# Attention row-maximum pass: two key chunks of one query tile folded into one group through the score ring, with the group schedule and semaphore counts renumbered

A Trainium2 kernel in raw Bass, reviewed for correctness before it was run.

## The reference

~~~python
import numpy as np
import jax
import jax.numpy as jnp
def _softmax(x, axis=-1):
    return jax.nn.softmax(x, axis=axis)
def _gelu(x):
    return jax.nn.gelu(x, approximate=True)
def _silu(x):
    return jax.nn.silu(x)
def _sigmoid(x):
    return jax.nn.sigmoid(x)
def _layernorm(x, axis=-1, eps=1e-05):
    m = jnp.mean(x, axis=axis, keepdims=True)
    v = jnp.var(x, axis=axis, keepdims=True)
    return (x - m) / jnp.sqrt(v + eps)
def _scatter_add(tgt, idx, src, axis=0):
    return tgt.at[idx].add(src)
def _segment_sum(src, seg, n):
    return jax.ops.segment_sum(src, seg, n)
kernel_name = 'mk_adaln_d1_jaxref_r4_0b277d'
def setup_inputs(seed: int=0):
    np.random.seed(seed)
    _w = jnp.asarray
    def _L0_attn_setup():
        import jax, jax.numpy as jnp
        import numpy as np
        DIM = 256
        NUM_HEADS = 16
        HEAD_DIM = DIM // NUM_HEADS
        key = jax.random.key(seed)
        ks = jax.random.split(key, 10)
        B, T, D = (2, 512, DIM)
        s = 1.0 / np.sqrt(D)
        inp = {'x': jax.random.normal(ks[0], (B, T, D), dtype=jnp.float32), 'W_q': jax.random.normal(ks[1], (D, D), dtype=jnp.float32) * s, 'b_q': jnp.zeros((D,), dtype=jnp.float32), 'W_k': jax.random.normal(ks[2], (D, D), dtype=jnp.float32) * s, 'b_k': jnp.zeros((D,), dtype=jnp.float32), 'W_v': jax.random.normal(ks[3], (D, D), dtype=jnp.float32) * s, 'b_v': jnp.zeros((D,), dtype=jnp.float32), 'W_o': jax.random.normal(ks[4], (D, D), dtype=jnp.float32) * s, 'b_o': jnp.zeros((D,), dtype=jnp.float32), 'W_s': jax.random.normal(ks[5], (D, D), dtype=jnp.float32) * s}
        return inp
    _L0_attn_in = _L0_attn_setup()
    def _L0_ffn_setup():
        import jax, jax.numpy as jnp
        import numpy as np
        B, S, HID, DFF, E, K = (4, 512, 256, 1024, 8, 512)
        key = jax.random.key(seed)
        ks = jax.random.split(key, 4)
        sc_h = 1.0 / np.sqrt(HID)
        sc_f = 1.0 / np.sqrt(DFF)
        return {'x': jax.random.normal(ks[0], (B, S, HID), jnp.float32), 'router_w': jax.random.normal(ks[1], (HID, E), jnp.float32) * sc_h, 'router_b': jnp.zeros((E,), jnp.float32), 'w1': jax.random.normal(ks[2], (E, HID, DFF), jnp.float32) * sc_h, 'b1': jnp.zeros((E, DFF), jnp.float32), 'w2': jax.random.normal(ks[3], (E, DFF, HID), jnp.float32) * sc_f, 'b2': jnp.zeros((E, HID), jnp.float32)}
    _L0_ffn_in = _L0_ffn_setup()
    _L0_c = _w((lambda *s: np.random.randn(*s).astype(np.float32) * 0.05)(2, 256))
    _L0_wmod = _w((lambda *s: np.random.randn(*s).astype(np.float32) * 0.05)(256, 6 * 256) * 256 ** (-0.5))
    _d = {'L0_attn_x': _L0_attn_in['x'], 'L0_attn_W_q': _L0_attn_in['W_q'], 'L0_attn_b_q': _L0_attn_in['b_q'], 'L0_attn_W_k': _L0_attn_in['W_k'], 'L0_attn_b_k': _L0_attn_in['b_k'], 'L0_attn_W_v': _L0_attn_in['W_v'], 'L0_attn_b_v': _L0_attn_in['b_v'], 'L0_attn_W_o': _L0_attn_in['W_o'], 'L0_attn_b_o': _L0_attn_in['b_o'], 'L0_attn_W_s': _L0_attn_in['W_s'], 'L0_ffn_router_w': _L0_ffn_in['router_w'], 'L0_ffn_router_b': _L0_ffn_in['router_b'], 'L0_ffn_w1': _L0_ffn_in['w1'], 'L0_ffn_b1': _L0_ffn_in['b1'], 'L0_ffn_w2': _L0_ffn_in['w2'], 'L0_ffn_b2': _L0_ffn_in['b2'], 'L0_c': _L0_c, 'L0_wmod': _L0_wmod}
    _x0 = _d['L0_attn_x']
    _d['L0_attn_x'] = jax.random.normal(jax.random.fold_in(jax.random.key(seed), 1), (2, 2048, 256), dtype=_x0.dtype)
    del _x0
    return _d
def reference(L0_attn_x, L0_attn_W_q, L0_attn_b_q, L0_attn_W_k, L0_attn_b_k, L0_attn_W_v, L0_attn_b_v, L0_attn_W_o, L0_attn_b_o, L0_attn_W_s, L0_ffn_router_w, L0_ffn_router_b, L0_ffn_w1, L0_ffn_b1, L0_ffn_w2, L0_ffn_b2, L0_c, L0_wmod):
    def _L0_attn_ref(x, W_q, b_q, W_k, b_k, W_v, b_v, W_o, b_o, W_s):
        import jax, jax.numpy as jnp
        import numpy as np
        DIM = 256
        NUM_HEADS = 16
        HEAD_DIM = DIM // NUM_HEADS
        B, T, D = x.shape
        H, Hd = (NUM_HEADS, HEAD_DIM)
        q = x @ W_q + b_q
        k = x @ W_k + b_k
        v = x @ W_v + b_v
        q = q @ W_s
        q = q.reshape(B, T, H, Hd).transpose(0, 2, 1, 3)
        k = k.reshape(B, T, H, Hd).transpose(0, 2, 1, 3)
        v = v.reshape(B, T, H, Hd).transpose(0, 2, 1, 3)
        scores = jnp.einsum('bhqd,bhkd->bhqk', q, k) / jnp.sqrt(jnp.float32(Hd))
        attn = jax.nn.softmax(scores, axis=-1)
        out = jnp.einsum('bhqk,bhkd->bhqd', attn, v)
        out = out.transpose(0, 2, 1, 3).reshape(B, T, D)
        return out @ W_o + b_o
    def _L0_ffn_ref(x, router_w, router_b, w1, b1, w2, b2):
        import jax, jax.numpy as jnp
        import numpy as np
        B, S, HID, DFF, E, K = (4, 512, 256, 1024, 8, 512)
        b, s, h = x.shape
        xf = x.reshape(-1, h)
        logits = xf @ router_w + router_b
        scores = jax.nn.softmax(logits, axis=-1)
        G, idx = jax.lax.top_k(scores.T, K)
        toks = xf[idx]
        h1 = jax.nn.relu(jnp.einsum('ekh,ehf->ekf', toks, w1) + b1[:, None, :])
        eo = jnp.einsum('ekf,efh->ekh', h1, w2) + b2[:, None, :]
        contrib = (eo * G[..., None]).reshape(-1, h)
        y = jnp.zeros_like(xf).at[idx.reshape(-1)].add(contrib)
        return y.reshape(b, s, h)
    x = L0_attn_x
    mod = (_silu(L0_c) @ L0_wmod).reshape(L0_c.shape[0], 6, 1, -1)
    sa, ca, ga, sb, cb, gb = (mod[:, 0], mod[:, 1], mod[:, 2], mod[:, 3], mod[:, 4], mod[:, 5])
    ga = (2 * (ga >= 0) - 1) * jnp.maximum(jnp.abs(ga), 0.25)
    gb = (2 * (gb >= 0) - 1) * jnp.maximum(jnp.abs(gb), 0.25)
    h = _layernorm(x, axis=-1) * (1 + ca) + sa
    x = x + ga * _L0_attn_ref(h, L0_attn_W_q, L0_attn_b_q, L0_attn_W_k, L0_attn_b_k, L0_attn_W_v, L0_attn_b_v, L0_attn_W_o, L0_attn_b_o, L0_attn_W_s)
    h = _layernorm(x, axis=-1) * (1 + cb) + sb
    x = x + gb * _L0_ffn_ref(h, L0_ffn_router_w, L0_ffn_router_b, L0_ffn_w1, L0_ffn_b1, L0_ffn_w2, L0_ffn_b2)
    return x
_drawn_inputs = setup_inputs
def setup_inputs(seed=0):
    import zlib
    import numpy as np
    out = dict(_drawn_inputs(seed))
    spreads = {'L0_attn_b_q': (0.0, 0.8),
     'L0_attn_b_k': (0.0, 2.0),
     'L0_attn_b_v': (0.0, 0.275),
     'L0_attn_b_o': (0.0, 0.307),
     'L0_ffn_router_b': (0.0, 0.8),
     'L0_ffn_b1': (0.0, 0.8),
     'L0_ffn_b2': (0.0, 0.8)}
    factors = {'L0_attn_W_q': 3.173, 'L0_attn_W_k': 3.078, 'L0_attn_W_v': 2.971, 'L0_attn_W_s': 3.15}
    for name, (base, spread) in spreads.items():
        noise = np.random.default_rng([zlib.crc32(name.encode()), seed]).standard_normal(out[name].shape)
        drawn = base * np.exp(spread * noise) if base else spread * noise
        out[name] = jnp.asarray(drawn.astype(out[name].dtype))
    for name, factor in factors.items():
        out[name] = (out[name] * factor).astype(out[name].dtype)
    return out
~~~

## The kernel before

This version passed the check below.

Parts that the change does not touch are left out, as marked.

~~~python
from contextlib import ExitStack
import concourse.bass as bass
from concourse import mybir
F32 = mybir.dt.float32
BF16 = mybir.dt.bfloat16
F32R = mybir.dt.float32r
I32 = mybir.dt.int32
U32 = mybir.dt.uint32
ALU = mybir.AluOpType
ACT = mybir.ActivationFunctionType
AX = mybir.AxisListType
P = 128
NB = 2
T = 2048
D = 256
KD = D // P
H = 16
HD = D // H
G = NB * H
KT = T // P
NT = NB * KT
CH = 512
CT = CH // P
NCH = T // CH
EPS = 1e-5
SCALE = float(HD) ** -0.5
E = 8
FF = 1024
NF = FF // P
CAP = 512
CC = CAP // P
SPLIT = 3
SCORE_BANKS = 3
PIECES = 2
PAIRS_Q = (0, 0, 1)
PAIRS_K = (0, 1, 0)
KROWS = HD * len(PAIRS_Q)
MROWS = KROWS + PIECES
HALF = 64
NBUF = 3
PAD = 192
HALVES = 2
TH = T // HALVES
UNITS = G * HALVES
STEPS = UNITS * KT
STRIP = TH // 4
QT = TH // P
LEAD = 8
AHEAD = KT + LEAD
EARLY = 3
EARLY_GROUPS = 25
BLOCK = 3
DELAY = 2
UNIT_CHUNKS = 2 * KT
BLOCKS = -(-UNIT_CHUNKS // BLOCK)
FIRST_BLOCK = UNIT_CHUNKS - (BLOCKS - 1) * BLOCK
QB = CH // 4
PTS = 6
HG = D // HD // KD
DIGITS = (8, 7)
LOW_BITS = 2 * DIGITS[1]
HID_BUFS = 4
TAKEN = 2 * CAP
ROUNDS = sum(DIGITS)
GATHER_SPARE = 14
class Link:
    def __init__(self, engine, sem):
        self.engine, self.sem = engine, sem
        self.base, self.round, self.per, self.n = 0, 0, 0, 0
    def loop(self, reg, per):
        self.base += self.n
        self.round, self.per, self.n = reg, per, 0
    def end(self, rounds):
        assert self.n == self.per, (self.n, self.per)
        self.base += rounds * self.per
# ... lines 76 to 80 left out
def adaln_moe_block(nc, x, w_q, b_q, w_k, b_k, w_v, b_v, w_o, b_o, w_s, router_w, router_b,
                    w1, b1, w2, b2, c, w_mod, out):
    ctx = ExitStack()
    with ctx:
        ctx.enter_context(nc.allow_non_contiguous_dma("small columns of biases"))
        def sb(name, shape, dt=F32):
            return ctx.enter_context(nc.sbuf_tensor(name, shape, dt))
        def sem(name):
            return ctx.enter_context(nc.semaphore(name))
        q_parts = nc.dram_tensor("q_parts", (PIECES, D, NB * T + PAD), F32, kind="Internal").ap()
        k_parts = nc.dram_tensor("k_parts", (PIECES, D, NB * T + PAD), F32, kind="Internal").ap()
        m_dram = nc.dram_tensor("m_rows", (UNITS, PIECES, 2, CH), F32, kind="Internal").ap()
        r_dram = nc.dram_tensor("inverse_sums", (G // HG * HALVES, HG, TH), F32, kind="Internal").ap()
        o_dram = nc.dram_tensor("o_rows", (UNITS, P, STRIP), F32, kind="Internal").ap()
        h2_dram = nc.dram_tensor("h2_rows", (NB * T, D), F32, kind="Internal").ap()
        ps = ctx.enter_context(nc.psum_tensor("ps", [P, 8 * 512], F32))
# ... lines 97 to 109 left out
        rstd = sb("rstd", [P, NT])
        rstd2 = sb("rstd2", [P, 2, CT])
        logits = sb("logits", [P, NT, E])
        stats = sb("stats", [P, 2, CT, 6])
        mv = sb("mv", [P, NT, 2])
        nwt = sb("nwt", [P, 3, NT])
        v_all = sb("v_all", [P, NT, D])
        with_heads = ExitStack()
        ao = with_heads.enter_context(nc.sbuf_tensor("ao", [P, NB * KD, T], F32, side="right"))
        qp = sb("qp", [P, NBUF, T // 2], F32R)
        kp = sb("kp", [P, NBUF, T], F32R)
        pt = with_heads.enter_context(nc.sbuf_tensor("pt", [P, PTS, TH], F32, side="right"))
        v_st = sb("v_st", [P, NBUF, KT, 32])
        pmax = sb("pmax", [P, 2, 2 * KT])
        rowmax = sb("rowmax", [P, 32])
        rowmax_t = sb("rowmax_t", [P, 32])
        m_parts = sb("m_parts", [P, 2, PIECES, 32])
        o_sb = sb("o_sb", [P, 2, STRIP])
        sums_c = sb("sums_c", [P, HALVES, TH // HD])
        stage_a = sb("stage_a", [P, 2, CT * D])
        stage_b = sb("stage_b", [P, 2, CT * D])
        inv = stage_a[:].rearrange("p s (a t) -> p (s a t)", t=TH)
        wo_sb = stage_b[:, 0, 2 * D:4 * D].rearrange("p (k n) -> p k n", k=KD)
        bo_row = stage_b[:, 1, 2 * D:3 * D]
        x_all = ao[:, :, :].rearrange("p a b -> p (a b)").rearrange("p (t d) -> p t d", d=D)
        h_t = [pt[:, 2 * i, :].rearrange("p (k t) -> p k t", k=KD) for i in range(2)]
        x_rows = x.rearrange("b (t p) d -> p (b t) d", p=P)
        out_rows = out.rearrange("b (t p) d -> p (b t) d", p=P)
        h2_rows = h2_dram.rearrange("(t p) d -> p t d", p=P)
        link_dve_sem, link_act_sem, link_pool_sem = sem("dve_step"), sem("act_step"), sem("pool_step")
        def newton(v, link, y, var, root, tmp):
            link(v.reciprocal(y, root))
            link(v.tensor_tensor(tmp, y, y, ALU.mult))
            link(v.tensor_tensor(tmp, tmp, var, ALU.mult))
            link(v.tensor_scalar(tmp, tmp, -0.5, 1.5, ALU.mult, ALU.add))
            link(v.tensor_tensor(y, y, tmp, ALU.mult))
        passed = sem("passed")
# ... lines 147 to 155 left out
        loads_of_head = 4 * len(PAIRS_Q)
        def load_rows(sp, u, rows, cols, r):
            i, j = PAIRS_Q[r], PAIRS_K[r]
            for half in range(2):
                at = HALF * half + r * HD
                chunks_of_half = q_parts[i, rows, cols].rearrange("r (c f t) -> f r c t", f=2, t=CH)
                sp.dma_start(qp[at:at + HD, u, :].bitcast(F32).rearrange("r (c t) -> r c t", t=CH),
                             chunks_of_half[half]).then_inc(operands_in[u], 16)
                sp.dma_start(kp[at:at + HD, u, :].bitcast(F32), k_parts[j, rows, cols]).then_inc(operands_in[u], 16)
        def place_maxima(sp, u):
            h, f = divmod(u, HALVES)
            sp.wait_ge(parts_made, u + 1)
            for b in range(4):
                sp.dma_start(m_dram[u].rearrange("s h (a b j) -> b (h a) s j", b=4, j=32)[b],
                             m_parts[32 * b:32 * b + QT, u % 2]).then_inc(maxima_saved[u % 2], 16)
            sp.wait_ge(maxima_saved[u % 2], (u // 2 + 1) * 64)
            for half in range(2):
                at = HALF * half + KROWS
                sp.dma_start(qp[at:at + PIECES, h % NBUF, f * CH:(f + 1) * CH].bitcast(F32),
                             m_dram[u, :, half]).then_inc(maxima_in[u % 2], 16)
        def split_maxima(pool, g, u):
            pool.wait_ge(rowmax_turned, u + 1)
            if u > 1:
                pool.wait_ge(maxima_saved[u % 2], (u // 2) * 64)
            high, low = (m_parts[:, u % 2, i, :] for i in range(PIECES))
            g.tensor_copy(high.bitcast(F32R), rowmax_t[:]).then_inc(high_made, 1)
            pool.wait_ge(high_made, u + 1)
            g.tensor_tensor(low, rowmax_t[:], high, ALU.subtract).then_inc(parts_made, 1)
        def fill_group(pe, n, slot):
            u, k = divmod(n, KT)
            h, f = divmod(u, HALVES)
            r, a, c = h % NBUF, f * (QT // 2) + k // NCH, k % NCH
            for half in range(2):
                rows = slice(HALF * half, HALF * half + KROWS)
                last = nc.tensor.matmul(slot[:, half * CH:(half + 1) * CH], qp[rows, r, a * P:(a + 1) * P],
                                        kp[rows, r, c * CH:(c + 1) * CH], start=True, stop=True)
            last.then_inc(groups_full, 1)
        def reduce_group(dve, v, n, slot):
            u, k = divmod(n, KT)
            dve.wait_ge(groups_full, n + 1)
            v.reduce_max(pmax[:, u % 2, 2 * k:2 * k + 2], slot.rearrange("p (f t) -> p f t", f=2),
                         AX.X).then_inc(groups_out, 1)
            if k == 0 and u > 0:
                join_maxima(dve, v, u - 1)
            if n == STEPS - 1:
                join_maxima(dve, v, u)
        def join_maxima(dve, v, u):
            dve.wait_ge(groups_out, (u + 1) * KT)
            if u > 0:
                dve.wait_ge(rowmax_turned, u)
            v.tensor_reduce(rowmax[:, 0:QT].rearrange("p (f a) -> p f a", f=2),
                            pmax[:, u % 2, :].rearrange("p (a c f) -> p f a c", c=NCH, f=2),
                            AX.X, ALU.max).then_inc(rowmax_made, 1)
            dve.wait_ge(rowmax_made, u + 1)
            if u > 0:
                dve.wait_ge(parts_made, u)
            v.transpose(rowmax_t[:], rowmax[:]).then_inc(rowmax_turned, 1)
        with_x = ExitStack()
        xb = with_x.enter_context(nc.sbuf_tensor("xb", [P, NT, D], F32))
        side = xb[:].rearrange("p t d -> p (t d)")
        side_used = 0
        def on_side(rows, *shape):
            nonlocal side_used
            n = 1
# ... lines 220 to 245 left out
        columns_out = sem("columns_out")
        rstd_ready, transposed, ht_ready = sem("rstd_ready"), sem("transposed"), sem("ht_ready")
        unit_full, v_full, v_out = sem("unit_full"), sem("v_full"), sem("v_out")
        high_done, low_done = sem("high_done"), sem("low_done")
        stored = [sem(f"stored{u}") for u in range(4)]
        PIECE_TILES = ((0, CT), (CT, 2 * CT), (2 * CT, KT), (KT, NT))
        GROUPS_OF = {NCH: ("u3", "t", "v0", "v1")}
        for n in range(NCH + 1, chunks):
            GROUPS_OF[n] = ("u0", "u1", "u2", "u3", "t", "v0", "v1")
        scores_full, scores_out = sem("scores_full"), sem("scores_out")
        def group_at(n, place):
            if place not in GROUPS_OF.get(n, ()):
                return None
            return sum(len(GROUPS_OF[m]) for m in range(NCH, n)) + GROUPS_OF[n].index(place)
        first_slot = bank(5, 2)
        def unit_bank(n, u):
            return bank(2 + u if n < NCH else 2 + u % 2)
        def v_bank(n, half):
            return bank(6 + half if n < NCH else 4 + 3 * half)
        def order(n):
            return (2, 3, 0, 1) if n == 0 else (0, 1, 2, 3)
        def unit_bias(u):
            return (bqs_col, bk_col)[u // 2][:, u % 2:u % 2 + 1]
# ... lines 269 to 271 left out
        def project_sp(sp):
# ... lines 273 to 305 left out
            for u in range(NBUF):
                for half in range(2):
                    at = HALF * half + KROWS
                    sp.dma_start(kp[at:at + PIECES, u, :].bitcast(F32).rearrange("r (c t) -> r c t", t=CH),
                                 minus.unsqueeze(1).broadcast_to([PIECES, NCH, CH])).then_inc(minus_in, 16)
            for n in range(chunks):
                if n == chunks - 1:
# ... lines 313 to 343 left out
        def project_act(act):
            for b in range(NB):
                act.dma_start(c_t[:, 0, :, b], c[b].rearrange("(k p) -> p k", p=P),
                              allow_slow_non_contiguous=True).then_inc(c_in, 16)
            for dst, src in ((wq_sb, w_q), (ws_sb, w_s)):
                act.dma_start(dst[:], src.rearrange("(k p) n -> p k n", p=P)).then_inc(q_in, 16)
            act.dma_start(bq_col[:], b_q.rearrange("(k p) -> p k", p=P),
                          allow_slow_non_contiguous=True).then_inc(q_in, 16)
            act.wait_ge(c_in, 32)
            nc.scalar.activation(c_t[:, 1], c_t[:, 0], ACT.Exp, scale=-1.0).then_inc(exp_c, 1)
            act.dma_start(bk_col[:], b_k.rearrange("(k p) -> p k", p=P),
                          allow_slow_non_contiguous=True).then_inc(w_in, 16)
            for dst, src in ((wk_sb[:], w_k), (wv_sb[:], w_v)):
                act.dma_start(dst, src.rearrange("(k p) n -> p k n", p=P)).then_inc(w_in, 16)
# ... lines 358 to 398 left out
        def project_dve(dve):
# ... lines 400 to 405 left out
            def spread(j):
# ... lines 407 to 414 left out
                link(v.tensor_scalar(var, var, 1.0 / D, EPS, ALU.mult, ALU.add))
                v.scalar_tensor_tensor(var, tmp, 0.25, var, ALU.mult, ALU.add).then_inc(var_done, 1)
            def invert_root(j):
                t0, t1 = PIECE_TILES[j]
# ... lines 419 to 428 left out
            def add_bias_v(n, half):
                dve.wait_ge(v_full, n * 2 + half + 1)
                at = n * CT + half * 2
                v.tensor_tensor(v_all[:, at:at + 2, :], v_bank(n, half).rearrange("p (t d) -> p t d", d=D),
                                bv_row[:].unsqueeze(1).broadcast_to([P, 2, D]), ALU.add).then_inc(v_out, 1)
            def reduce_at(n, place):
                m = group_at(n, place)
                if m is not None:
                    reduce_group(dve, v, m, first_slot)
            dve.wait_ge(iota_done, 1)
            v.tensor_scalar(ident[:], iota_i[:], float(P), None, ALU.is_equal).then_inc(ident_done, 1)
            v.tensor_scalar(ident_bf[:], iota_i[:], float(P), None, ALU.is_equal)
            dve.wait_ge(exp_c, 1)
# ... lines 442 to 468 left out
            for n in range(chunks):
                for i, u in enumerate(order(n)):
                    reduce_at(n, f"u{u}")
                    dve.wait_ge(high_done, n * 4 + (i + 1))
                    v.scalar_tensor_tensor(parts[u][:, 1], unit_bank(n, u), unit_bias(u), parts[u][:, 0],
                                           ALU.add, ALU.subtract).then_inc(low_done, 1)
                if n == 2:
                    dve.wait_ge(late_full, 1)
# ... lines 477 to 488 left out
                if n == 2:
                    measure(KT + KT // 2, NT)
                    spread(3)
                    invert_root(3)
                    dve.sem_inc(rstd_ready, 1)
                reduce_at(n, "t")
                for half in range(2):
                    add_bias_v(n, half)
                    reduce_at(n, f"v{half}")
                if n + 2 < NCH:
                    normalise(n + 2)
        def scores(pe, s, half):
            u, kt = divmod(s, KT)
            h, f = divmod(u, HALVES)
            n = s * 2 + half
            if kt == 0 and half == 0:
                pe.wait_ge(maxima_in[u % 2], (u // 2 + 1) * 32)
            if n == 0:
                pe.wait_ge(minus_in, 16 * 2 * NBUF)
            if n == 2:
                pe.wait_ge(low_done, chunks * 4 - 1)
            if n >= SCORE_BANKS:
                pe.wait_ge(scores_out, n - SCORE_BANKS + 1)
            rows = slice(HALF * half, HALF * half + MROWS)
            nc.tensor.matmul(bank(n % SCORE_BANKS), kp[rows, h % NBUF, kt * P:(kt + 1) * P],
                             qp[rows, h % NBUF, f * CH:(f + 1) * CH], start=True, stop=True).then_inc(scores_full, 1)
        def project_pe(pe):
            mm = nc.tensor.matmul
            def turn_chunk(n):
                if n < NCH:
                    pe.wait_ge(xn_ready, n + 1)
                else:
                    pe.wait_ge(xn_ready_b, n - NCH + 1)
                if n > 0:
# ... lines 523 to 528 left out
            def unit(n, u):
# ... lines 530 to 534 left out
                elif n > 1:
                    pe.wait_ge(low_done, at - 3 if n < NCH else at - 1)
                w = (wqs, wk_sb)[u // 2]
                for k in range(KD):
# ... lines 539 to 572 left out
            def group_after(n, place):
# ... lines 574 to 581 left out
                else:
                    pe.wait_ge(groups_out, m)
                fill_group(pe, m, first_slot)
            pe.wait_ge(ident_done, 1)
# ... lines 586 to 663 left out
        def post_sp(sp, load_last_inverse):
            for n in range(chunks):
# ... lines 666 to 668 left out
                sp.wait_ge(y_out, n * 2 + 2)
                sp.dma_start(out_rows[:, rows, :], xb[:, rows, :]).then_inc(out_stored, 16)
            sp.wait_ge(out_stored, 16 * chunks)
        def post_act(act, take_last_output):
# ... lines 673 to 689 left out
        def post_dve(dve, link, invert_first, invert_last):
            v = nc.vector
            def residual(n):
                par = n % 2
                for half in range(2):
                    dve.wait_ge(y_full, n * 2 + half + 1)
                    rows = xb[:, n * CT + half * 2:n * CT + half * 2 + 2, :]
                    v.tensor_tensor(rows, y_bank(half).rearrange("p (t d) -> p t d", d=D), rows, ALU.add).then_inc(y_out, 1)
                dve.wait_ge(y_out, n * 2 + 2)
                for t in range(CT):
# ... lines 700 to 717 left out
            def take_logits(n):
                dve.wait_ge(l_full, n + 1)
                v.tensor_tensor(logits[:, n * CT:(n + 1) * CT, :],
                                logits_bank(n)[:, 0:CT * E].rearrange("p (t e) -> p t e", e=E),
                                rb_row[:].unsqueeze(1).broadcast_to([P, CT, E]), ALU.add).then_inc(l_out, 1)
            dve.wait_ge(xb_ready, 2 * NB)
            dve.wait_ge(late_in, 16 * 6)
# ... lines 725 to 732 left out
                    residual(n + 1)
                normalise_rows(n)
                if n > 1:
                    take_logits(n - 2)
            take_logits(chunks - 2)
            take_logits(chunks - 1)
        def project_rows(pe, n):
            if n == 0:
                pe.wait_ge(xb_ready, 2 * NB)
                pe.wait_ge(groups_out, STEPS)
                pe.wait_ge(normalised, G // HG // NB * HALVES)
            if n >= NCH and n % 2 == 0:
                pe.wait_ge(normalised, (G // HG - 1) * HALVES + (n - NCH) // 2 + 1)
            for half in range(2):
                if n > 0:
                    pe.wait_ge(y_out, n * 2 + half - 1)
                for t in range(2):
                    at = (n % NCH) * CH + (half * 2 + t) * P
                    for k in range(KD):
                        last = nc.tensor.matmul(y_bank(half)[:, t * D:(t + 1) * D], ao[:, n // NCH * KD + k, at:at + P],
                                                wog[:, n // NCH, k, :], start=k == 0, stop=k == KD - 1)
                last.then_inc(y_full, 1)
# ... lines 755 to 757 left out
        def post_pe(pe):
# ... lines 759 to 766 left out
            def route(n):
                pe.wait_ge(h2t_ready, n * 2 + 2)
                if n == 1:
                    pe.wait_ge(acc_out, UNITS)
                if n > 1:
                    pe.wait_ge(l_out, n - 1)
# ... lines 773 to 790 left out
        with nc.Block() as block:
# ... lines 792 to 798 left out
            def blocks_until(n):
                u, c = divmod(n, UNIT_CHUNKS)
                return u * BLOCKS + (c - FIRST_BLOCK) // BLOCK + 2
            def chunks_of(block):
                u, b = divmod(block, BLOCKS)
                end = u * UNIT_CHUNKS + FIRST_BLOCK + b * BLOCK
# ... lines 805 to 815 left out
                    sp.dma_start(inv[h * HD:(h + 1) * HD, f * TH:(f + 1) * TH],
                                 r_dram[at, h].partition_broadcast(HD)).then_inc(inverse_in[f], 16)
            def normalise(g, k, f):
                part = ao[:, k, f * TH:(f + 1) * TH]
                return g.tensor_tensor(part, part, inv[:, f * TH:(f + 1) * TH], ALU.mult)
            @block.sync
            def _(sp):
                project_sp(sp)
                def load_next(g):
                    sp.wait_ge(scores_full, (g + 1) * HALVES * KT * 2)
                    if g == 0:
                        for w in range(4):
                            sp.wait_ge(stored[w], stored_by(w, chunks))
                    h = g + NBUF
                    for r in range(len(PAIRS_Q)):
                        load_rows(sp, h % NBUF, slice((h % H) * HD, (h % H + 1) * HD), slice((h // H) * T, (h // H + 1) * T), r)
                def store_output(u):
                    sp.wait_ge(acc_out, u + 1)
                    sp.dma_start(o_dram[u], o_sb[:, u % 2, :]).then_inc(o_stored[u % 2], 16)
# ... lines 835 to 887 left out
            def _(pool):
                project_pool(pool)
                def stage_v(h, r):
                    nc.gpsimd.tensor_copy(v_st[:, r, :, 0:HD],
                                          v_all[:, (h // H) * KT:(h // H + 1) * KT, (h % H) * HD:(h % H + 1) * HD]).then_inc(v_staged, 1)
                def restage_v(h):
                    pool.wait_ge(pv_done, (h - NBUF + 1) * HALVES * BLOCKS)
                    stage_v(h, h % NBUF)
                g = nc.gpsimd
# ... lines 897 to 908 left out
                for m in (0, 3):
# ... lines 910 to 912 left out
                    link(g.tensor_tensor(size, gates, sign, ALU.mult))
                    link(g.tensor_scalar(size, size, 0.25, None, ALU.max))
                    link(g.tensor_tensor(gates, size, sign, ALU.mult))
                link(g.tensor_scalar(mod_row[:, :, 2, :], mod_row[:, :, 2, :], 1.0, None, ALU.add))
                for b in range(NB):
                    ga = mod_row[:, b, 0, :]
                    link(g.tensor_tensor(wog[:, b], wo_sb, ga.unsqueeze(1).broadcast_to([P, KD, D]), ALU.mult))
                    link(g.tensor_tensor(gbo[:, b, :], bo_row, ga, ALU.mult))
                link.base, link.n = link.base + link.n, 0
                for u in range(1, UNITS):
                    split_maxima(pool, g, u)
                    if 6 <= u < 6 + 2 * NB:
                        b, half = (u - 6) // 2, KT // 2
                        t = (u - 6) * half
                        pool.wait_ge(xb_in[b], 16)
                        g.tensor_tensor(xb[:, t:t + half, :], xb[:, t:t + half, :],
                                        gbo[:, b:b + 1, :].broadcast_to([P, half, D]), ALU.add).then_inc(xb_ready, 1)
                    if u % HALVES == 0 and u // HALVES - 1 + NBUF < G:
                        restage_v(u // HALVES - 1 + NBUF)
                    done, f = divmod(u - 3, HALVES)
                    if u > 2 and done % HG == HG - 1:
                        normalise_part(done // HG, f)
                for f in range(HALVES):
                    normalise_part(G // HG - 1, f)
            @block.scalar
            def _(act):
                project_act(act)
                def take_output(u):
                    act.wait_ge(pv_done, (u + 1) * BLOCKS)
                    if u > 1:
                        act.wait_ge(o_stored[u % 2], (u // 2) * 16)
                    nc.scalar.copy(o_sb[:, u % 2, :], acc).then_inc(acc_out, 1)
                for n in range(STEPS * 2):
                    if n % UNIT_CHUNKS == BLOCK and n > UNIT_CHUNKS:
                        take_output(n // UNIT_CHUNKS - 1)
                    s, half = divmod(n, 2)
                    if half == 0 and s in (0, 2):
                        act.wait_ge(v_full, chunks * 2 - 2 + s)
                    if half == 0 and s in (1, 3, 4, 5):
                        w = (2, 3, 0, 1)[(1, 3, 4, 5).index(s)]
                        act.wait_ge(stored[w], stored_by(w, chunks))
                    if s >= PTS:
                        act.wait_ge(pv_done, blocks_until(n - 2 * PTS))
                    act.wait_ge(scores_full, n + 1)
                    nc.scalar.activation(pt[:, s % PTS, half * CH:(half + 1) * CH], bank(n % SCORE_BANKS),
                                         ACT.Exp, scale=SCALE).then_inc(scores_out, 1)
                post_act(act, lambda: take_output(UNITS - 1))
            @block.vector
            def _(dve):
                project_dve(dve)
                v = nc.vector
                def invert(u):
                    h, f = divmod(u, HALVES)
                    dve.wait_ge(sums_in[f], (h + 1) * 128)
                    inverse(v, f).then_inc(inverse_made, 1)
                for n in range(EARLY_GROUPS, STEPS):
                    u, k = divmod(n, KT)
                    done = u - 3
                    if k == AHEAD % KT and done >= 0 and done // HALVES % HG == HG - 1:
                        invert(done)
                    reduce_group(dve, v, n, group_slot(n))
                def invert_last():
                    dve.wait_ge(sums_in[1], G * 128)
                    inverse(v, 1).then_inc(inverse_made, 1)
                post_dve(dve, links["dve"], lambda: invert(UNITS - 2), invert_last)
            @block.tensor
            def _(pe):
                project_pe(pe)
                mm = nc.tensor.matmul
                def next_group(n):
                    u, k = divmod(n, KT)
                    h, f = divmod(u, HALVES)
                    r = h % NBUF
                    if f == 0 and k == 0:
                        pe.wait_ge(operands_in[r], (h // NBUF + (r > 0)) * 16 * loads_of_head)
                    if n == EARLY_GROUPS:
                        pe.wait_ge(low_done, chunks * 4)
                        pe.wait_ge(v_out, chunks * 2 - 1)
                    pe.wait_ge(groups_out, n - 1)
                    fill_group(pe, n, group_slot(n))
                def weigh(block):
                    u, b = divmod(block, BLOCKS)
                    h = u // HALVES
                    if b == 0:
                        pe.wait_ge(v_staged, h + 1)
                        pe.wait_ge(v_out, chunks * 2)
                        if u > 0:
                            pe.wait_ge(acc_out, u)
                    ready = chunks_of(block)
                    pe.wait_ge(scores_out, ready[-1] + 1)
                    for s in sorted({n // 2 for n in ready}):
                        kt = s % KT
                        halves = [n % 2 for n in ready if n // 2 == s]
                        first, many = halves[0], len(halves)
                        probs = pt[:, s % PTS, first * CH:(first + many) * CH].rearrange("p (h t) -> p h t", h=many)
                        for j in range(4):
                            last = mm(acc[32 * j:32 * (j + 1), first * QB:(first + many) * QB], v_st[:, h % NBUF, kt, :],
                                      probs[:, :, j * QB:(j + 1) * QB], start=kt == 0, stop=kt == KT - 1)
                    last.then_inc(pv_done, 1)
                next_group(EARLY_GROUPS)
                for s in range(1, EARLY):
                    for half in range(2):
                        scores(pe, s, half)
                blocks = UNITS * BLOCKS
                group, chunk = EARLY_GROUPS + 1, 2 * EARLY
                for block in range(DELAY, blocks):
                    weigh(block - DELAY)
                    b = block % BLOCKS
                    many = FIRST_BLOCK if b == DELAY else BLOCK
                    twice = b != DELAY and (b == 0 or b > DELAY and b % 2 == 1) or block == 2 * DELAY
                    for n in range(many):
                        if n == (0 if twice or b == DELAY else 1) and group < STEPS:
                            next_group(group)
                            group += 1
                        scores(pe, *divmod(chunk, 2))
                        chunk += 1
                    if twice and group < STEPS:
                        next_group(group)
                        group += 1
                    if block == blocks - DELAY:
                        project_rows(pe, 0)
                for block in range(blocks - DELAY, blocks):
                    weigh(block)
                post_pe(pe)
        with_x.close()
        with ExitStack() as s2:
            def sb2(name, shape, dt=F32):
                return s2.enter_context(nc.sbuf_tensor(name, shape, dt))
# ... lines 1041 to 1099 left out
            with nc.Block() as block:
# ... lines 1101 to 1108 left out
                def _(pool):
# ... lines 1110 to 1117 left out
                    links["pool"].n += 1
                    pool.wait_ge(link_pool_sem, links["pool"].base + links["pool"].n)
                    g.memset(restart[:, :, 0:1], 0.0).then_inc(consts, 1)
                    g.iota(codes[:], pattern=[[P, CC]], base=TAKEN, channel_multiplier=0, allow_small_or_imprecise_dtypes=True)
# ... lines 1122 to 1139 left out
                def _(act):
# ... lines 1141 to 1150 left out
                    for r in range(ROUNDS):
# ... lines 1152 to 1154 left out
                        with nc.allow_low_precision(reason="a sum of 256 signs is exact"):
                            nc.scalar.activation(signs[:], (high, low)[phase], ACT.Sign, bias=limits[:, 2:3], scale=-1.0,
                                                 accum_out=sign_sum[:]).then_inc(signed, 1)
                        if r == 0:
                            act.wait_ge(low_cut, 1)
# ... lines 1160 to 1163 left out
                def _(dve):
# ... lines 1165 to 1193 left out
                    def digit(r):
# ... lines 1195 to 1198 left out
                        for j in range(2):
                            v.tensor_scalar(above[:, j, :], (high, low)[phase], limits[:, j:j + 1], None, ALU.is_ge, ALU.add,
                                            accum_out=count[:, j:j + 1]).then_inc(counted, 1)
                        if r == 0:
                            v.tensor_scalar(bits_low, bits, (1 << LOW_BITS) - 1, None, ALU.bitwise_and).then_inc(low_cut, 1)
                        if not last_digit:
                            v.scalar_tensor_tensor(next_base[:], steps_of[:], -0.75, limits[:], ALU.mult, ALU.add)
# ... lines 1206 to 1208 left out
                        if not last_digit:
                            v.scalar_tensor_tensor(limits[:], passed_n[:].to_broadcast([P, 3]), step, next_base[:],
                                                   ALU.mult, ALU.add).then_inc(limits_set, 1)
                            dve.wait_ge(limits_set, r + 2)
                        else:
# ... lines 1214 to 1255 left out
                def _(pe):
# ... lines 1257 to 1274 left out
                    for r in range(ROUNDS):
# ... lines 1276 to 1279 left out
                        pe.wait_ge(counted, r * 2 + 2)
                        mm(bank(1)[:, 0:2], same_m2[:], count[:], start=True, stop=True).then_inc(totalled, 1)
                        if r + 2 < 2 * chunks:
                            turn_rows(r + 2)
# ... lines 1284 to 1290 left out
                    for j, mask in enumerate((masks[:, 1], sel[:])):
# ... lines 1292 to 1295 left out
                        mm(bank(4 + j)[:, 0:E * NT], ones_bf[:], flat(ahead[:]), start=True, stop=False)
                        mm(bank(4 + j)[:, 0:E * NT], below[:], flat(mask), start=False, stop=True).then_inc(prefix_out, 1)
            gather_at = sb2("gather_at", [P, 2, CC], U32)
            scatter_at = sb2("scatter_at", [P, 2, CC], U32)
# ... lines 1300 to 1325 left out
            with nc.Block() as block:
# ... lines 1327 to 1335 left out
                def _(pool):
# ... lines 1337 to 1344 left out
                    def scatter(e):
# ... lines 1346 to 1348 left out
                        for cc in range(CC):
                            pool.wait_ge(contrib_ready, e * CC + (cc + 1))
                            nc.gpsimd.indirect_dma_start(
                                out_flat, bass.IndirectOffsetOnAxis(ap=scatter_at[:, e % 2, cc:cc + 1], axis=0),
                                contrib[:, cc, :], None, compute_op=ALU.add).then_inc(added, 16)
                    gather(0)
                    pool.sem_inc(gather_issued, 1)
# ... lines 1356 to 1413 left out
                def _(dve):
# ... lines 1415 to 1431 left out
                    def take_list(n):
# ... lines 1433 to 1438 left out
                        v.tensor_scalar(second[:, 0, n, :], made[:, 0], float(T), None, ALU.is_lt)
                        v.tensor_scalar(second[:, 1, n, :], made[:, 0], float(T), None, ALU.is_ge).then_inc(second_made, 1)
                        link(v.tensor_copy(token[:, n, :], made[:, 0]))
                    def set_scatter(e):
# ... lines 1443 to 1471 left out
                    for g8 in range(4):
                        make_one_hot(0, g8)
                    v.tensor_scalar(share[:], ident[:], 0.0, 1.0 / HALF, ALU.mult, ALU.add).then_inc(share_set, 1)
                    take_list(0)
                    dve.wait_ge(gather_issued, 1)
                    take_w1_low(dve, 0)
                    dve.wait_ge(b2_high, 1)
                    v.tensor_tensor(b2_p[HALF:P], b2_row[HALF:P], b2_p[HALF:P].bitcast(F32), ALU.subtract).then_inc(b2_done, 1)
                    take_tokens_low(0)
                    take_w2_low(0)
# ... lines 1482 to 1509 left out
                def _(pe):
# ... lines 1511 to 1529 left out
                    def make_list(n):
                        pe.wait_ge(list_out, n + 1)
                        mm(bank(6)[:, 2 * P:2 * P + 2 * CC], list_t[:], weights[:].rearrange("r v c -> r (v c)"),
                           start=True, stop=True).then_inc(list_made, 1)
                    def first_layer(e, f):
                        pe.wait_ge(hid_out, e * NF + f + 1)
# ... lines 1536 to 1580 left out
_INS = ["L0_attn_x", "L0_attn_W_q", "L0_attn_b_q", "L0_attn_W_k", "L0_attn_b_k", "L0_attn_W_v", "L0_attn_b_v",
        "L0_attn_W_o", "L0_attn_b_o", "L0_attn_W_s", "L0_ffn_router_w", "L0_ffn_router_b", "L0_ffn_w1", "L0_ffn_b1",
        "L0_ffn_w2", "L0_ffn_b2", "L0_c", "L0_wmod"]
def kernel(**inputs):
# ... lines 1585 to 1589 left out
    for name in _INS:
        a = np.ascontiguousarray(inputs[name])
        arrays[name] = a
        args.append(nc.dram_tensor(name, a.shape, mybir.dt.from_np(a.dtype), kind="ExternalInput").ap())
    out = nc.dram_tensor("y", (NB, T, D), F32, kind="ExternalOutput").ap()
# ... lines 1595 to 1597 left out
~~~

## The change

The change takes one of sixteen groups per unit off the Vector engine's row-maximum pass. For the last query tile of units 2 to 61, PE computes the difference of the scores against key chunks 2 and 3 into a bank of the score ring, using a negated copy of the queries made by Pool. ScalarE applies Relu to it, and one Vector instruction per half adds the chunk 3 scores and takes the maximum, since max(a, b) = relu(a − b) + b. The tables `GROUPS`, `GROUP_OF`, `RING` and `FOLD_RING` renumber groups and ring positions so that every wait keeps its meaning.

~~~diff
--- before.py
+++ after.py
@@ -62,8 +62,22 @@
 HID_BUFS = 4
 TAKEN = 2 * CAP
 ROUNDS = sum(DIGITS)
 GATHER_SPARE = 14
+LOWEST = -3.0e38
+FOLD_TILE, FOLD_FROM, FOLD_END = KT // NCH - 1, 2, UNITS - 2
+FOLD_K = FOLD_TILE * NCH + NCH - 1
+FOLD_PLACES = (5, 6)
+def folds(u):
+    return FOLD_FROM <= u < FOLD_END
+GROUPS = [(u, k) for u in range(UNITS) for k in range(KT) if not (folds(u) and k == FOLD_K - 1)]
+GROUP_OF = {at: n for n, at in enumerate(GROUPS)}
+FOLD_BEFORE = {(u - 1) * UNIT_CHUNKS + at: (u, half) for u in range(FOLD_FROM, FOLD_END) for half, at in enumerate(FOLD_PLACES)}
+RING, FOLD_RING = [], {}
+for chunk in range(UNITS * UNIT_CHUNKS):
+    if chunk in FOLD_BEFORE:
+        FOLD_RING[FOLD_BEFORE[chunk]] = len(RING) + len(FOLD_RING)
+    RING.append(len(RING) + len(FOLD_RING))
 class Link:
     def __init__(self, engine, sem):
         self.engine, self.sem = engine, sem
         self.base, self.round, self.per, self.n = 0, 0, 0, 0
@@ -118,8 +132,9 @@
         ao = with_heads.enter_context(nc.sbuf_tensor("ao", [P, NB * KD, T], F32, side="right"))
         qp = sb("qp", [P, NBUF, T // 2], F32R)
         kp = sb("kp", [P, NBUF, T], F32R)
         pt = with_heads.enter_context(nc.sbuf_tensor("pt", [P, PTS, TH], F32, side="right"))
+        q_minus = sb("q_minus", [P, P], F32R)
         v_st = sb("v_st", [P, NBUF, KT, 32])
         pmax = sb("pmax", [P, 2, 2 * KT])
         rowmax = sb("rowmax", [P, 32])
         rowmax_t = sb("rowmax_t", [P, 32])
@@ -130,8 +145,9 @@
         stage_b = sb("stage_b", [P, 2, CT * D])
         inv = stage_a[:].rearrange("p s (a t) -> p (s a t)", t=TH)
         wo_sb = stage_b[:, 0, 2 * D:4 * D].rearrange("p (k n) -> p k n", k=KD)
         bo_row = stage_b[:, 1, 2 * D:3 * D]
+        fold = stage_b[:, 0, :].rearrange("p (h t) -> p h t", h=2)
         x_all = ao[:, :, :].rearrange("p a b -> p (a b)").rearrange("p (t d) -> p t d", d=D)
         h_t = [pt[:, 2 * i, :].rearrange("p (k t) -> p k t", k=KD) for i in range(2)]
         x_rows = x.rearrange("b (t p) d -> p (b t) d", p=P)
         out_rows = out.rearrange("b (t p) d -> p (b t) d", p=P)
@@ -181,27 +197,37 @@
             g.tensor_copy(high.bitcast(F32R), rowmax_t[:]).then_inc(high_made, 1)
             pool.wait_ge(high_made, u + 1)
             g.tensor_tensor(low, rowmax_t[:], high, ALU.subtract).then_inc(parts_made, 1)
         def fill_group(pe, n, slot):
-            u, k = divmod(n, KT)
+            u, k = GROUPS[n]
             h, f = divmod(u, HALVES)
             r, a, c = h % NBUF, f * (QT // 2) + k // NCH, k % NCH
             for half in range(2):
                 rows = slice(HALF * half, HALF * half + KROWS)
                 last = nc.tensor.matmul(slot[:, half * CH:(half + 1) * CH], qp[rows, r, a * P:(a + 1) * P],
                                         kp[rows, r, c * CH:(c + 1) * CH], start=True, stop=True)
             last.then_inc(groups_full, 1)
         def reduce_group(dve, v, n, slot):
-            u, k = divmod(n, KT)
+            u, k = GROUPS[n]
             dve.wait_ge(groups_full, n + 1)
-            v.reduce_max(pmax[:, u % 2, 2 * k:2 * k + 2], slot.rearrange("p (f t) -> p f t", f=2),
-                         AX.X).then_inc(groups_out, 1)
+            if folds(u) and k == FOLD_K:
+                if u < FOLD_FROM + 2:
+                    v.memset(pmax[:, u % 2, 2 * k - 2:2 * k], LOWEST)
+                for half in range(2):
+                    dve.wait_ge(scores_out, FOLD_RING[u, half] + 1)
+                    last = v.tensor_tensor_reduce(fold[:, half, :], slot[:, half * CH:(half + 1) * CH], fold[:, half, :],
+                                                  1.0, LOWEST, ALU.add, ALU.max,
+                                                  accum_out=pmax[:, u % 2, 2 * k + half:2 * k + half + 1])
+                last.then_inc(groups_out, 1)
+            else:
+                v.reduce_max(pmax[:, u % 2, 2 * k:2 * k + 2], slot.rearrange("p (f t) -> p f t", f=2),
+                             AX.X).then_inc(groups_out, 1)
             if k == 0 and u > 0:
                 join_maxima(dve, v, u - 1)
-            if n == STEPS - 1:
+            if n == len(GROUPS) - 1:
                 join_maxima(dve, v, u)
         def join_maxima(dve, v, u):
-            dve.wait_ge(groups_out, (u + 1) * KT)
+            dve.wait_ge(groups_out, GROUP_OF[u, KT - 1] + 1)
             if u > 0:
                 dve.wait_ge(rowmax_turned, u)
             v.tensor_reduce(rowmax[:, 0:QT].rearrange("p (f a) -> p f a", f=2),
                             pmax[:, u % 2, :].rearrange("p (a c f) -> p f a c", c=NCH, f=2),
@@ -251,9 +277,9 @@
         PIECE_TILES = ((0, CT), (CT, 2 * CT), (2 * CT, KT), (KT, NT))
         GROUPS_OF = {NCH: ("u3", "t", "v0", "v1")}
         for n in range(NCH + 1, chunks):
             GROUPS_OF[n] = ("u0", "u1", "u2", "u3", "t", "v0", "v1")
-        scores_full, scores_out = sem("scores_full"), sem("scores_out")
+        scores_full, scores_out, q_negated = sem("scores_full"), sem("scores_out"), sem("q_negated")
         def group_at(n, place):
             if place not in GROUPS_OF.get(n, ()):
                 return None
             return sum(len(GROUPS_OF[m]) for m in range(NCH, n)) + GROUPS_OF[n].index(place)
@@ -496,22 +522,46 @@
                     add_bias_v(n, half)
                     reduce_at(n, f"v{half}")
                 if n + 2 < NCH:
                     normalise(n + 2)
+        def ring_bank(at):
+            return bank(at % SCORE_BANKS)
+        def fold_scores(pe, u, half):
+            h, f = divmod(u, HALVES)
+            at, a = FOLD_RING[u, half], f * (QT // 2) + FOLD_TILE
+            rows = slice(HALF * half, HALF * half + KROWS)
+            pe.wait_ge(q_negated, u - FOLD_FROM + 1)
+            pe.wait_ge(scores_out, at - SCORE_BANKS + 1)
+            nc.tensor.matmul(ring_bank(at), qp[rows, h % NBUF, a * P:(a + 1) * P],
+                             kp[rows, h % NBUF, 2 * CH:3 * CH], start=True, stop=False)
+            nc.tensor.matmul(ring_bank(at), q_minus[rows, :],
+                             kp[rows, h % NBUF, 3 * CH:4 * CH], start=False, stop=True).then_inc(scores_full, 1)
+        def negate_queries(pool, g, u):
+            h, f = divmod(u, HALVES)
+            r, a = h % NBUF, f * (QT // 2) + FOLD_TILE
+            pool.wait_ge(operands_in[r], (h // NBUF + (r > 0)) * 16 * loads_of_head)
+            pool.wait_ge(parts_made, u)
+            if u > FOLD_FROM:
+                pool.wait_ge(scores_full, FOLD_RING[u - 1, 1] + 1)
+            for half in range(2):
+                rows = slice(HALF * half, HALF * half + KROWS)
+                links["pool"](g.tensor_scalar(q_minus[rows, :], qp[rows, r, a * P:(a + 1) * P].bitcast(F32), -1.0, None, ALU.mult))
+            pool.sem_inc(q_negated, 1)
         def scores(pe, s, half):
             u, kt = divmod(s, KT)
             h, f = divmod(u, HALVES)
             n = s * 2 + half
+            at = RING[n]
             if kt == 0 and half == 0:
                 pe.wait_ge(maxima_in[u % 2], (u // 2 + 1) * 32)
             if n == 0:
                 pe.wait_ge(minus_in, 16 * 2 * NBUF)
             if n == 2:
                 pe.wait_ge(low_done, chunks * 4 - 1)
-            if n >= SCORE_BANKS:
-                pe.wait_ge(scores_out, n - SCORE_BANKS + 1)
+            if at >= SCORE_BANKS:
+                pe.wait_ge(scores_out, at - SCORE_BANKS + 1)
             rows = slice(HALF * half, HALF * half + MROWS)
-            nc.tensor.matmul(bank(n % SCORE_BANKS), kp[rows, h % NBUF, kt * P:(kt + 1) * P],
+            nc.tensor.matmul(ring_bank(at), kp[rows, h % NBUF, kt * P:(kt + 1) * P],
                              qp[rows, h % NBUF, f * CH:(f + 1) * CH], start=True, stop=True).then_inc(scores_full, 1)
         def project_pe(pe):
             mm = nc.tensor.matmul
             def turn_chunk(n):
@@ -738,9 +788,9 @@
             take_logits(chunks - 1)
         def project_rows(pe, n):
             if n == 0:
                 pe.wait_ge(xb_ready, 2 * NB)
-                pe.wait_ge(groups_out, STEPS)
+                pe.wait_ge(groups_out, len(GROUPS))
                 pe.wait_ge(normalised, G // HG // NB * HALVES)
             if n >= NCH and n % 2 == 0:
                 pe.wait_ge(normalised, (G // HG - 1) * HALVES + (n - NCH) // 2 + 1)
             for half in range(2):
@@ -821,9 +871,9 @@
             @block.sync
             def _(sp):
                 project_sp(sp)
                 def load_next(g):
-                    sp.wait_ge(scores_full, (g + 1) * HALVES * KT * 2)
+                    sp.wait_ge(scores_full, RING[(g + 1) * HALVES * UNIT_CHUNKS - 1] + 1)
                     if g == 0:
                         for w in range(4):
                             sp.wait_ge(stored[w], stored_by(w, chunks))
                     h = g + NBUF
@@ -920,8 +970,10 @@
                     link(g.tensor_tensor(gbo[:, b, :], bo_row, ga, ALU.mult))
                 link.base, link.n = link.base + link.n, 0
                 for u in range(1, UNITS):
                     split_maxima(pool, g, u)
+                    if folds(u + 1):
+                        negate_queries(pool, g, u + 1)
                     if 6 <= u < 6 + 2 * NB:
                         b, half = (u - 6) // 2, KT // 2
                         t = (u - 6) * half
                         pool.wait_ge(xb_in[b], 16)
@@ -941,9 +993,16 @@
                     act.wait_ge(pv_done, (u + 1) * BLOCKS)
                     if u > 1:
                         act.wait_ge(o_stored[u % 2], (u // 2) * 16)
                     nc.scalar.copy(o_sb[:, u % 2, :], acc).then_inc(acc_out, 1)
+                def take_fold(u, half):
+                    act.wait_ge(scores_full, FOLD_RING[u, half] + 1)
+                    if u > FOLD_FROM:
+                        act.wait_ge(groups_out, GROUP_OF[u - 1, FOLD_K] + 1)
+                    nc.scalar.activation(fold[:, half, :], ring_bank(FOLD_RING[u, half]), ACT.Relu).then_inc(scores_out, 1)
                 for n in range(STEPS * 2):
+                    if n in FOLD_BEFORE:
+                        take_fold(*FOLD_BEFORE[n])
                     if n % UNIT_CHUNKS == BLOCK and n > UNIT_CHUNKS:
                         take_output(n // UNIT_CHUNKS - 1)
                     s, half = divmod(n, 2)
                     if half == 0 and s in (0, 2):
@@ -952,10 +1011,10 @@
                         w = (2, 3, 0, 1)[(1, 3, 4, 5).index(s)]
                         act.wait_ge(stored[w], stored_by(w, chunks))
                     if s >= PTS:
                         act.wait_ge(pv_done, blocks_until(n - 2 * PTS))
-                    act.wait_ge(scores_full, n + 1)
-                    nc.scalar.activation(pt[:, s % PTS, half * CH:(half + 1) * CH], bank(n % SCORE_BANKS),
+                    act.wait_ge(scores_full, RING[n] + 1)
+                    nc.scalar.activation(pt[:, s % PTS, half * CH:(half + 1) * CH], ring_bank(RING[n]),
                                          ACT.Exp, scale=SCALE).then_inc(scores_out, 1)
                 post_act(act, lambda: take_output(UNITS - 1))
             @block.vector
             def _(dve):
@@ -964,10 +1023,10 @@
                 def invert(u):
                     h, f = divmod(u, HALVES)
                     dve.wait_ge(sums_in[f], (h + 1) * 128)
                     inverse(v, f).then_inc(inverse_made, 1)
-                for n in range(EARLY_GROUPS, STEPS):
-                    u, k = divmod(n, KT)
+                for n in range(EARLY_GROUPS, len(GROUPS)):
+                    u, k = GROUPS[n]
                     done = u - 3
                     if k == AHEAD % KT and done >= 0 and done // HALVES % HG == HG - 1:
                         invert(done)
                     reduce_group(dve, v, n, group_slot(n))
@@ -979,9 +1038,9 @@
             def _(pe):
                 project_pe(pe)
                 mm = nc.tensor.matmul
                 def next_group(n):
-                    u, k = divmod(n, KT)
+                    u, k = GROUPS[n]
                     h, f = divmod(u, HALVES)
                     r = h % NBUF
                     if f == 0 and k == 0:
                         pe.wait_ge(operands_in[r], (h // NBUF + (r > 0)) * 16 * loads_of_head)
@@ -998,9 +1057,9 @@
                         pe.wait_ge(v_out, chunks * 2)
                         if u > 0:
                             pe.wait_ge(acc_out, u)
                     ready = chunks_of(block)
-                    pe.wait_ge(scores_out, ready[-1] + 1)
+                    pe.wait_ge(scores_out, RING[ready[-1]] + 1)
                     for s in sorted({n // 2 for n in ready}):
                         kt = s % KT
                         halves = [n % 2 for n in ready if n // 2 == s]
                         first, many = halves[0], len(halves)
@@ -1019,15 +1078,19 @@
                     weigh(block - DELAY)
                     b = block % BLOCKS
                     many = FIRST_BLOCK if b == DELAY else BLOCK
                     twice = b != DELAY and (b == 0 or b > DELAY and b % 2 == 1) or block == 2 * DELAY
+                    if b == BLOCKS // 2 and block > BLOCKS:
+                        twice = False
                     for n in range(many):
-                        if n == (0 if twice or b == DELAY else 1) and group < STEPS:
+                        if n == (0 if twice or b == DELAY else 1) and group < len(GROUPS):
                             next_group(group)
                             group += 1
+                        if chunk in FOLD_BEFORE:
+                            fold_scores(pe, *FOLD_BEFORE[chunk])
                         scores(pe, *divmod(chunk, 2))
                         chunk += 1
-                    if twice and group < STEPS:
+                    if twice and group < len(GROUPS):
                         next_group(group)
                         group += 1
                     if block == blocks - DELAY:
                         project_rows(pe, 0)
~~~

## The check

The check is the build for the chip, then a run in the instruction-level simulator with its race detector on. The run must end, and the outputs must be finite and agree with the reference within bounds. The ways it can end:

A. it passes
B. a data race: two accesses to the same memory (SBUF, PSUM or DRAM) that nothing orders, a PSUM bank conflict among them
C. a semaphore race: a wait that different increments can meet, or an increment or clear that is not ordered with a wait and can change what the wait sees
D. deadlock or hang: instructions wait on each other for ever, whether the build finds the cycle, the simulator stops, or the run times out
E. NaN or inf turns up in an output or on the way
F. wrong values: finite, but they differ from the reference by more than the check allows
G. a read of memory that was never written or still holds another tile's data, or an access out of bounds
H. the build refuses the kernel: no space, an operand or instruction that the hardware rules do not allow, or a check of the builder such as low-precision accumulation
I. the chip stops the program with an error

## The review, before the run

**Group counts.** There are 64 units. `folds(u)` holds for 2..61, so `GROUPS` has 1024 − 60 = 964 entries. PE enters the block loop with 26 groups issued. Unit 0's blocks add 14, giving 40, and each later unit adds 15 because `twice = False` at b = 5. After unit w, 40 + 15w are issued. Unit w+2 starts at index 32 + 15w, so the lead stays at 8. The 964th is issued in unit 62 at b = 6, so none is left over. `project_rows` waits for `len(GROUPS)`, and each fold group increments `groups_out` once, through `last`.

**Ring counts.** `FOLD_BEFORE` keys are (u−1)·32 + 5 and + 6, from 37 to 1926. PE's inline chunks start at 6, so every key is met. PE and ACT both insert the fold just before the same chunk, so both follow ring order. All visible waits on `scores_full` and `scores_out` use `RING` or `FOLD_RING`. The last `weigh` waits for `RING[2047] + 1`, so PE has seen every ring bank emptied before `post_pe`.

**Deadlock.**
- Fold (u, ·) is issued in unit u−1 at b = 1 and 2; group (u, 15) follows at b = 4.
- It needs `q_negated`, from Pool's iteration u−1 after `split_maxima(u−1)`. That needs the join at group (u, 0), which PE issued in unit u−2.
- `take_fold` waits on group (u−1, 15), a unit older.
- PE first needs group (u, 15) drained at group (u+1, 1), at b = 6. `weigh` of b = 4 has already required chunk 13's exp, hence both folds.
- Pool's `scores_full` wait for fold (u−1, 1) points at chunk (u−2)·32 + 6, also older. No cycle.

**`q_minus`.** Pool writes it and PE reads it. The writes go through `links["pool"]`, then `pool.sem_inc(q_negated, 1)`. This is safe if a link waits after its operation; `dve.sem_inc(rstd_ready, 1)` after the linked `invert_root(3)` uses the same idiom. Rewriting waits for `FOLD_RING[u - 1, 1] + 1`. Only rows 0–47 and 64–111 are written and read.

**`qp`, `kp`.** Pool waits on `operands_in[r]` with PE's own expression. Reloading waits for the head's last score, which follows the fold and therefore Pool's read. `place_maxima` writes rows 48–49 and 112–113, which are disjoint.

**`fold` over `stage_b[:, 0, :]`.** Its second half is `wo_sb`. Pool finishes the linked `wog` products before its unit loop, and the first fold depends on that loop through `q_negated`. ACT writes again only after `groups_out` passes (u−1, 15). DVE reads after `scores_out`. In-place output is elementwise.

**`pmax`.** Columns 28–29 are set to `LOWEST` at units 2 and 3, one per parity. They stay so until units 62 and 63 write real maxima. The memset and first half carry no increment, but DVE finishes in order and the join waits on the later one.

**PSUM.** The Trainium skill's PSUM page says a start matmul clears its bank's written bits and the next accumulates. Here the start=True and start=False matmuls are adjacent in one ring bank, whose previous reader has been awaited. DVE reads only group slots and ACT only ring banks, so they share no bank in the fold.

**Numerics.** Negation is exact. The maximum is only the softmax shift, so a rounding-level change cancels in the normalisation. Relu is finite, and `LOWEST` never wins.

**Build.** `q_minus` adds 512 bytes per partition. `fold` reuses staging space, which suggests that room is short. Pool writing F32R has a precedent in `split_maxima`. The positional form of `tensor_tensor_reduce` has no other visible use.

**Least trust.** The `fold` alias deserves it least, because code left out might use `stage_b[:, 0, :]` during attention. After that come the new Vector instruction and the space. No visible line contradicts any of them.

A 0.77, B 0.06, C 0.02, D 0.04, E 0.01, F 0.02, G 0.01, H 0.06, I 0.01

Forecast: A

## The result

The version passed the check. It also gave the right result on a Trainium2 chip.

## An earlier try

An earlier version of this change failed with a data race:

~~~text
RaceCondition: Serialization hazard (Pool instruction with Q7 core 4 reading SBUF partitions 64-79 then Pool instruction with Q7 core 0 reading SBUF partitions 64-79): the earlier instruction is Pool instruction #48 and engine Pool is only synchronized with Pool instructions through #47 when the current instruction issues; two Q7 cores both reading, or both writing, the same 16 SBUF partitions at the same time can corrupt data and hang the Pool engine (seen on trn2 hardware). Make the Pool engine wait for the earlier instruction's completion before it issues the current one.
Earlier instruction:
I-2164 :  PL TensorTensor wait:S[high_made]>=2 out=[dt.float32@m_parts_set+96:[[128, 128], [1, 32]]] in=[dt.float32@rowmax_t_set:[[32, 128], [1, 32]], dt.float32@m_parts_set+64:[[128, 128], [1, 32]]] op=AluOpType.subtract  update:S[parts_made]++1
Current instruction:
[cut]
~~~

From that version to this one:

~~~diff
--- before.py
+++ after.py
@@ -533,24 +533,25 @@
             pe.wait_ge(scores_out, at - SCORE_BANKS + 1)
             nc.tensor.matmul(ring_bank(at), qp[rows, h % NBUF, a * P:(a + 1) * P],
                              kp[rows, h % NBUF, 2 * CH:3 * CH], start=True, stop=False)
             nc.tensor.matmul(ring_bank(at), q_minus[rows, :],
                              kp[rows, h % NBUF, 3 * CH:4 * CH], start=False, stop=True).then_inc(scores_full, 1)
         def negate_queries(pool, g, u):
             h, f = divmod(u, HALVES)
             r, a = h % NBUF, f * (QT // 2) + FOLD_TILE
             pool.wait_ge(operands_in[r], (h // NBUF + (r > 0)) * 16 * loads_of_head)
+            pool.wait_ge(parts_made, u)
             if u > FOLD_FROM:
                 pool.wait_ge(scores_full, FOLD_RING[u - 1, 1] + 1)
             for half in range(2):
                 rows = slice(HALF * half, HALF * half + KROWS)
-                last = g.tensor_scalar(q_minus[rows, :], qp[rows, r, a * P:(a + 1) * P].bitcast(F32), -1.0, None, ALU.mult)
-            last.then_inc(q_negated, 1)
+                links["pool"](g.tensor_scalar(q_minus[rows, :], qp[rows, r, a * P:(a + 1) * P].bitcast(F32), -1.0, None, ALU.mult))
+            pool.sem_inc(q_negated, 1)
         def scores(pe, s, half):
             u, kt = divmod(s, KT)
             h, f = divmod(u, HALVES)
             n = s * 2 + half
             at = RING[n]
             if kt == 0 and half == 0:
                 pe.wait_ge(maxima_in[u % 2], (u // 2 + 1) * 32)
             if n == 0:
                 pe.wait_ge(minus_in, 16 * 2 * NBUF)
~~~

## Which parts matter

Each of these was run through the same check:

- the change without its part at lines 945 to 969 (from `for n in range(STEPS * 2):`) of the kernel before: was refused by the build ("IndexError: list index out of range /   line 1651, in kernel: adaln_moe_block(nc, *args, out) /   line 1012, in adaln_moe_block: @block.vector")

## Why

**What the runs decide.** An earlier try of this change failed on Pool against itself. Its report names Pool instruction #48, the subtract of `split_maxima` with `wait:S[high_made]>=2`. That wait is `u + 1`, so it is the loop trip u = 1.

The subtract covers all 128 partitions, and the message has Q7 core 4 reading partitions 64–79. A later Pool instruction then reads 64–79 with core 0. The later instruction is cut, but the half = 1 multiply in `negate_queries` fits. Its rows are 64–111, and the message's core numbers fit cores counted from the operand's start. Half 0 starts at partition 0, so each core keeps its own partitions.

Pool was synchronised only through #47, which fits the copy covered by `pool.wait_ge(high_made, u + 1)`. Nothing on Pool had awaited #48.

**The order now.** `pool.wait_ge(parts_made, u)` closes that gap. In trip 1 the call is `negate_queries(pool, g, u + 1)`, so it waits for 2. Given one earlier split for unit 0, #48 itself raises `parts_made` to 2. A wait for `u - 1` would leave #48 open (not run).

The other edit sends both multiplies through `links["pool"]`. Instructions after them in the same trip, such as the copy in `restage_v`, read all partitions. By count, that copy's `pv_done` wait is met by PE work issued before the fold that uses the new `q_minus`, so it does not order the copy after the multiplies. The link must do so.

`pool.sem_inc(q_negated, 1)` is attached to neither multiply, so it too relies on the link having waited first. The Trainium skill's PSUM page says an increment on a sequencer instruction can fire while the engine still works. The link's body is left out.

**Numbering.** One list now sets each group's meaning. Units 2..61 fold, so `GROUPS` has 1024 − 60 = 964 entries. With lines 945 to 969 left as before, the build stopped with an IndexError under `@block.vector`. That fits the old bound `STEPS` running past entry 963 in `reduce_group`. The run says nothing about the ScalarE lines in the same part.

**The schedule on PE.** `if b == BLOCKS // 2 and block > BLOCKS` keeps the lead at 8 groups. Group (u, 15) is then the seventh group issued in unit u − 1, at b = 4, after both folds at b = 1 and 2.

Without that line the lead grows by one per unit (not run). At u = 7 the group two after (7, 15) would be the fourth issued, at b = 2. In PE code order its `pe.wait_ge(groups_out, n - 1)` would precede `fold_scores` for half 1. PE would wait for DVE to drain (7, 15), and DVE would wait for the `scores_out` of that unissued fold.

**Ring and `fold`.** PE and ScalarE both insert the fold before the same chunk, so ring positions agree. A wait left at `n + 1` would pass too early after the first fold (not run). ScalarE refills `fold` only after `groups_out` passes `GROUP_OF[u - 1, FOLD_K] + 1`. DVE reads it after `FOLD_RING[u, half] + 1`.

**Values.** relu(a − b) + b equals max(a, b) up to rounding, and the maximum only shifts the softmax. Columns 28 and 29 of `pmax` would otherwise keep the maxima of units 0 and 1. The memset to `LOWEST` removes them.

**Not settled.** The two repairs were not run apart. The cut instruction, the link's body and any left-out user of `stage_b[:, 0, :]` are not shown.

## On a chip

This version also gave the right result on a Trainium2 chip, which a simulator pass alone would have left open. That result does not show that every timing is safe; for the Pool hazard of the earlier try, the tool message itself says corrupted data and a hang of the Pool engine were seen on trn2 hardware. The number of chip runs is not shown.

## The review in hindsight

The forecast was right. The steps that carried it were the counts: 964 groups, a steady lead of 8, folds at b = 1 and 2 ahead of group (u, 15) at b = 4, and ring positions used alike by PE and ScalarE.

There is one real flaw. The review never set Pool against itself. Its `q_minus` paragraph says "Pool writes it and PE reads it" and treats the links only as cover for `sem_inc`. It does not mention `pool.wait_ge(parts_made, u)` in `negate_queries`, one of the two edits that separate this version from the failed one.

The code gave a cue. Pool waits there for a semaphore that Pool itself raises in `split_maxima`, which only makes sense as an order between two Pool instructions. The second multiply starts at partition 64, unlike the full-height subtract that comes before the two multiplies. The GPSIMD page warns that consecutive Pool instructions are no barrier between cores. That core 0 serves partitions 64–79 of such an operand comes only from the tool message.

"Least trust" went to the `fold` alias, and no run shown points there. The condition "safe if a link waits after its operation" was fairly left open, since that code is not shown.

## What to carry to other kernels

When Pool work is added on a slice that does not start at partition 0, check it against the Pool instructions before and after it, reads included. When some groups are dropped from a schedule, change every loop bound and index from the same table, since one loop left at the old count ran off the list at build time.
